# One-hot matmul lookup for the eight 1000-row tables, with the column spreading and the dense layers rescheduled

A Trainium2 kernel in raw Bass, reviewed for correctness before it was run.

## The reference

~~~python
import numpy as np
import jax
import jax.numpy as jnp
def _softmax(x, axis=-1):
    return jax.nn.softmax(x, axis=axis)
def _gelu(x):
    return jax.nn.gelu(x, approximate=True)
def _silu(x):
    return jax.nn.silu(x)
def _sigmoid(x):
    return jax.nn.sigmoid(x)
def _layernorm(x, axis=-1, eps=1e-05):
    m = jnp.mean(x, axis=axis, keepdims=True)
    v = jnp.var(x, axis=axis, keepdims=True)
    return (x - m) / jnp.sqrt(v + eps)
def _scatter_add(tgt, idx, src, axis=0):
    return tgt.at[idx].add(src)
def _segment_sum(src, seg, n):
    return jax.ops.segment_sum(src, seg, n)
kernel_name = 'mk_dlrm_tower_d1_rec_r8_a22263'
def setup_inputs(seed: int=0):
    np.random.seed(seed)
    _w = jnp.asarray
    def _rec_inputs():
        import jax
        import jax.numpy as jnp
        _tk = jax.random.key(seed)
        ids = jnp.stack([jax.random.randint(jax.random.fold_in(_tk, 200 + f), (512,), 0, v, jnp.int32) for f, v in enumerate([1250, 1000, 1250, 125000, 12500, 1000, 12500, 12500, 1250, 1250, 1250, 1000, 12500, 1250, 12500, 1250, 1000, 1000, 1250, 12500, 12500, 12500, 1000, 1250, 1000, 1000])], axis=1)
        tbl_0 = 0.05 * jax.random.normal(jax.random.fold_in(_tk, 500 + 0), (1250, 128), jnp.float32)
        tbl_1 = 0.05 * jax.random.normal(jax.random.fold_in(_tk, 500 + 1), (1000, 128), jnp.float32)
        tbl_2 = 0.05 * jax.random.normal(jax.random.fold_in(_tk, 500 + 2), (1250, 128), jnp.float32)
        tbl_3 = 0.05 * jax.random.normal(jax.random.fold_in(_tk, 500 + 3), (125000, 128), jnp.float32)
        tbl_4 = 0.05 * jax.random.normal(jax.random.fold_in(_tk, 500 + 4), (12500, 128), jnp.float32)
        tbl_5 = 0.05 * jax.random.normal(jax.random.fold_in(_tk, 500 + 5), (1000, 128), jnp.float32)
        tbl_6 = 0.05 * jax.random.normal(jax.random.fold_in(_tk, 500 + 6), (12500, 128), jnp.float32)
        tbl_7 = 0.05 * jax.random.normal(jax.random.fold_in(_tk, 500 + 7), (12500, 128), jnp.float32)
        tbl_8 = 0.05 * jax.random.normal(jax.random.fold_in(_tk, 500 + 8), (1250, 128), jnp.float32)
        tbl_9 = 0.05 * jax.random.normal(jax.random.fold_in(_tk, 500 + 9), (1250, 128), jnp.float32)
        tbl_10 = 0.05 * jax.random.normal(jax.random.fold_in(_tk, 500 + 10), (1250, 128), jnp.float32)
        tbl_11 = 0.05 * jax.random.normal(jax.random.fold_in(_tk, 500 + 11), (1000, 128), jnp.float32)
        tbl_12 = 0.05 * jax.random.normal(jax.random.fold_in(_tk, 500 + 12), (12500, 128), jnp.float32)
        tbl_13 = 0.05 * jax.random.normal(jax.random.fold_in(_tk, 500 + 13), (1250, 128), jnp.float32)
        tbl_14 = 0.05 * jax.random.normal(jax.random.fold_in(_tk, 500 + 14), (12500, 128), jnp.float32)
        tbl_15 = 0.05 * jax.random.normal(jax.random.fold_in(_tk, 500 + 15), (1250, 128), jnp.float32)
        tbl_16 = 0.05 * jax.random.normal(jax.random.fold_in(_tk, 500 + 16), (1000, 128), jnp.float32)
        tbl_17 = 0.05 * jax.random.normal(jax.random.fold_in(_tk, 500 + 17), (1000, 128), jnp.float32)
        tbl_18 = 0.05 * jax.random.normal(jax.random.fold_in(_tk, 500 + 18), (1250, 128), jnp.float32)
        tbl_19 = 0.05 * jax.random.normal(jax.random.fold_in(_tk, 500 + 19), (12500, 128), jnp.float32)
        tbl_20 = 0.05 * jax.random.normal(jax.random.fold_in(_tk, 500 + 20), (12500, 128), jnp.float32)
        tbl_21 = 0.05 * jax.random.normal(jax.random.fold_in(_tk, 500 + 21), (12500, 128), jnp.float32)
        tbl_22 = 0.05 * jax.random.normal(jax.random.fold_in(_tk, 500 + 22), (1000, 128), jnp.float32)
        tbl_23 = 0.05 * jax.random.normal(jax.random.fold_in(_tk, 500 + 23), (1250, 128), jnp.float32)
        tbl_24 = 0.05 * jax.random.normal(jax.random.fold_in(_tk, 500 + 24), (1000, 128), jnp.float32)
        tbl_25 = 0.05 * jax.random.normal(jax.random.fold_in(_tk, 500 + 25), (1000, 128), jnp.float32)
        _rk = jax.random.fold_in(_tk, 7)
        r_dense_features = -0.000520686 + 1.00062 * jax.random.normal(jax.random.fold_in(_rk, 101), (512, 128), jnp.float32)
        W_top1 = 0.0405887 * jax.random.normal(jax.random.fold_in(_tk, 801), (607, 512), jnp.float32)
        W_top2 = 0.0441942 * jax.random.normal(jax.random.fold_in(_tk, 802), (512, 256), jnp.float32)
        W_top3 = 0.0625 * jax.random.normal(jax.random.fold_in(_tk, 803), (256, 1), jnp.float32)
        b_top1 = jnp.zeros((512,), jnp.float32)
        b_top2 = jnp.zeros((256,), jnp.float32)
        return (r_dense_features, ids, tbl_0, tbl_1, tbl_2, tbl_3, tbl_4, tbl_5, tbl_6, tbl_7, tbl_8, tbl_9, tbl_10, tbl_11, tbl_12, tbl_13, tbl_14, tbl_15, tbl_16, tbl_17, tbl_18, tbl_19, tbl_20, tbl_21, tbl_22, tbl_23, tbl_24, tbl_25, W_top1, b_top1, W_top2, b_top2, W_top3)
    r_dense_features, ids, tbl_0, tbl_1, tbl_2, tbl_3, tbl_4, tbl_5, tbl_6, tbl_7, tbl_8, tbl_9, tbl_10, tbl_11, tbl_12, tbl_13, tbl_14, tbl_15, tbl_16, tbl_17, tbl_18, tbl_19, tbl_20, tbl_21, tbl_22, tbl_23, tbl_24, tbl_25, W_top1, b_top1, W_top2, b_top2, W_top3 = _rec_inputs()
    def _L0_rec_setup():
        import jax, jax.numpy as jnp
        import numpy as np
        F = 26
        N = F + 1
        _TRIU_I, _TRIU_J = np.triu_indices(N, k=1)
        key = jax.random.key(seed)
        k1, k2 = jax.random.split(key)
        B, D = (2048, 128)
        dense_features = jax.random.normal(k1, (B, D), dtype=jnp.float32)
        sparse_features = jax.random.normal(k2, (B, F, D), dtype=jnp.float32)
        return {'dense_features': dense_features, 'sparse_features': sparse_features}
    _L0_rec_all = _L0_rec_setup()
    _L0_rec_in = {k: v for k, v in _L0_rec_all.items() if k in ()}
    del _L0_rec_all
    return {'r_dense_features': r_dense_features, 'ids': ids, 'tbl_0': tbl_0, 'tbl_1': tbl_1, 'tbl_2': tbl_2, 'tbl_3': tbl_3, 'tbl_4': tbl_4, 'tbl_5': tbl_5, 'tbl_6': tbl_6, 'tbl_7': tbl_7, 'tbl_8': tbl_8, 'tbl_9': tbl_9, 'tbl_10': tbl_10, 'tbl_11': tbl_11, 'tbl_12': tbl_12, 'tbl_13': tbl_13, 'tbl_14': tbl_14, 'tbl_15': tbl_15, 'tbl_16': tbl_16, 'tbl_17': tbl_17, 'tbl_18': tbl_18, 'tbl_19': tbl_19, 'tbl_20': tbl_20, 'tbl_21': tbl_21, 'tbl_22': tbl_22, 'tbl_23': tbl_23, 'tbl_24': tbl_24, 'tbl_25': tbl_25, 'W_top1': W_top1, 'b_top1': b_top1, 'W_top2': W_top2, 'b_top2': b_top2, 'W_top3': W_top3}
def reference(r_dense_features, ids, tbl_0, tbl_1, tbl_2, tbl_3, tbl_4, tbl_5, tbl_6, tbl_7, tbl_8, tbl_9, tbl_10, tbl_11, tbl_12, tbl_13, tbl_14, tbl_15, tbl_16, tbl_17, tbl_18, tbl_19, tbl_20, tbl_21, tbl_22, tbl_23, tbl_24, tbl_25, W_top1, b_top1, W_top2, b_top2, W_top3):
    import jax
    import jax.numpy as jnp
    def _L0_rec_ref(dense_features, sparse_features):
        import jax, jax.numpy as jnp
        import numpy as np
        F = 26
        N = F + 1
        _TRIU_I, _TRIU_J = np.triu_indices(N, k=1)
        combined = jnp.concatenate([dense_features[:, None, :], sparse_features], axis=1)
        interactions = jnp.einsum('bnd,bmd->bnm', combined, combined)
        interactions_flat = interactions[:, _TRIU_I, _TRIU_J]
        return jnp.concatenate([dense_features, interactions_flat], axis=1)
    e = jnp.stack([tbl_0[ids[:, 0]], tbl_1[ids[:, 1]], tbl_2[ids[:, 2]], tbl_3[ids[:, 3]], tbl_4[ids[:, 4]], tbl_5[ids[:, 5]], tbl_6[ids[:, 6]], tbl_7[ids[:, 7]], tbl_8[ids[:, 8]], tbl_9[ids[:, 9]], tbl_10[ids[:, 10]], tbl_11[ids[:, 11]], tbl_12[ids[:, 12]], tbl_13[ids[:, 13]], tbl_14[ids[:, 14]], tbl_15[ids[:, 15]], tbl_16[ids[:, 16]], tbl_17[ids[:, 17]], tbl_18[ids[:, 18]], tbl_19[ids[:, 19]], tbl_20[ids[:, 20]], tbl_21[ids[:, 21]], tbl_22[ids[:, 22]], tbl_23[ids[:, 23]], tbl_24[ids[:, 24]], tbl_25[ids[:, 25]]], axis=1)
    z = _L0_rec_ref(r_dense_features, e)
    z = z.reshape(z.shape[0], -1)
    h = jnp.concatenate([z, r_dense_features], axis=1)
    h = jnp.maximum(h @ W_top1 + b_top1, 0.0)
    h = jnp.maximum(h @ W_top2 + b_top2, 0.0)
    y = h @ W_top3
    return y
_drawn_inputs = setup_inputs
def setup_inputs(seed=0):
    import zlib
    import numpy as np
    out = dict(_drawn_inputs(seed))
    spreads = {'b_top1': (0.0, 0.1), 'b_top2': (0.0, 0.1)}
    factors = {}
    for name, (base, spread) in spreads.items():
        noise = np.random.default_rng([zlib.crc32(name.encode()), seed]).standard_normal(out[name].shape)
        drawn = base * np.exp(spread * noise) if base else spread * noise
        out[name] = jnp.asarray(drawn.astype(out[name].dtype))
    for name, factor in factors.items():
        out[name] = (out[name] * factor).astype(out[name].dtype)
    return out
~~~

## The kernel before

This version passed the check below.

~~~python
from contextlib import ExitStack
import concourse.bass as bass
from concourse import mybir
F32 = mybir.dt.float32
I32 = mybir.dt.int32
ALU = mybir.AluOpType
ACT = mybir.ActivationFunctionType
P = 128
Q = 32
NQ = P // Q
HALF = Q // 2
FIELDS = 26
N = FIELDS + 1
COLS = N - 1
RUN = -(-COLS // NQ)
GROUPS = [(0, 4), (4, 4), (8, 4), (12, 4), (16, 4), (20, 4), (24, 2), (26, 1)]
OPEN = 1
PER_ENGINE = len(GROUPS) // 2
def quadrant_columns(g):
    return min(RUN, COLS - RUN * g)
def pair_row(c, k):
    return c * N - c * (c + 1) // 2 + k - c - 1
def dlrm(nc, dense, ids, tables, w1, b1, w2, b2, w3, out):
    batch = dense.shape[0]
    tiles = batch // P
    pairs = tiles // 2
    n1, n2 = w1.shape[1], w2.shape[1]
    t1, t2 = n1 // P, n2 // P
    npair = N * (N - 1) // 2
    dense_v = dense.rearrange("(p t) d -> p t d", t=tiles)
    ids_v = ids.rearrange("(p t) f -> p t f", t=tiles)
    ctx = ExitStack()
    with ctx:
        def sb(name, shape, dt=F32):
            return ctx.enter_context(nc.sbuf_tensor(name, shape, dt))
        def bank(name):
            return ctx.enter_context(nc.psum_tensor(name, [P, 512], F32))
        def sem(name):
            return ctx.enter_context(nc.semaphore(name))
        ids_ring = sb("ids_ring", [P, 2, FIELDS], I32)
        rows = sb("rows", [P, 2, N, P])
        vecs = sb("vecs", [P, P, N])
        dense_t = sb("dense_t", [P, P])
        pair_dots = sb("pair_dots", [P, RUN, P])
        w_pair = sb("w_pair", [P, RUN, n1])
        w_dense = sb("w_dense", [P, n1])
        w_again = sb("w_again", [P, n1])
        w2_sb = sb("w2_sb", [P, t1, n2])
        w3_sb = sb("w3_sb", [P, t2])
        b1_sb = sb("b1_sb", [P, t1])
        b2_sb = sb("b2_sb", [P, t2])
        h1 = sb("h1", [P, t1, P])
        h2 = sb("h2", [P, t2, P])
        y_sb = sb("y_sb", [P, tiles])
        ident = sb("ident", [P, P])
        turned = [bank(f"turned{i}") for i in range(2)]
        gram = [bank(f"gram{i}") for i in range(2)]
        acc = [bank(f"acc{i}") for i in range(2)]
        ids_loaded = [sem(f"ids_loaded{s}") for s in range(2)]
        dense_loaded = [sem(f"dense_loaded{s}") for s in range(2)]
        gathered = [[sem(f"gathered{s}_{f}") for f in range(FIELDS)] for s in range(2)]
        weights_cleared = sem("weights_cleared")
        weights_loaded = sem("weights_loaded")
        again_loaded = sem("again_loaded")
        weights_summed = sem("weights_summed")
        tiles_begun = sem("tiles_begun")
        ident_cleared = sem("ident_cleared")
        ident_ready = sem("ident_ready")
        grams_cleared = sem("grams_cleared")
        transposed = [sem(f"transposed{s}") for s in range(2)]
        placed = [sem("placed_by_vector"), sem("placed_by_scalar")]
        gram_done = sem("gram_done")
        spread = [sem("spread_by_scalar"), sem("spread_by_vector")]
        layer1_done = sem("layer1_done")
        relu1 = [sem("relu1_by_scalar"), sem("relu1_by_vector")]
        layer2_done = sem("layer2_done")
        relu2 = [sem("relu2_by_scalar"), sem("relu2_by_vector")]
        layer3_done = sem("layer3_done")
        y_kept = sem("y_kept")
        stored = sem("stored")
        block = ctx.enter_context(nc.Block())
        @block.sync
        def _(sp):
            with sp.Fori(0, pairs) as i:
                for s in range(2):
                    sp.wait_ge(transposed[s], i * len(GROUPS) + OPEN)
                    t = i * 2 + s
                    sp.dma_start(ids_ring[:, s, :], ids_v[:, bass.ds(t, 1), :]).then_inc(ids_loaded[s], 16)
                    sp.dma_start(rows[:, s, 0, :], dense_v[:, bass.ds(t, 1), :]).then_inc(dense_loaded[s], 16)
            sp.wait_ge(y_kept, tiles + OPEN)
            sp.dma_start(out.rearrange("(p t) o -> p (t o)", t=tiles), y_sb[:, :]).then_inc(stored, 16)
            sp.wait_ge(stored, 16)
        @block.gpsimd
        def _(pool):
            pool.memset(ident[:, :], 0.0).then_inc(ident_cleared, 1)
            pool.wait_ge(ident_cleared, 1)
            pool.affine_select(out=ident[:, :], in_=ident[:, :], compare_op=ALU.not_equal, fill=1.0, base=0,
                               pattern=[[-1, P]], channel_multiplier=1).then_inc(ident_ready, 1)
            with pool.Fori(0, pairs) as i:
                for s in range(2):
                    pool.wait_ge(ids_loaded[s], i * 16 + 16)
                    pool.sem_inc(tiles_begun, 1)
                    for f in range(FIELDS):
                        pool.indirect_dma_start(
                            out=rows[:, s, f + 1, :], out_offset=None, in_=tables[f],
                            in_offset=bass.IndirectOffsetOnAxis(ap=ids_ring[:, s, f:f + 1], axis=0),
                        ).then_inc(gathered[s][f], 16)
        def place(eng, copy, e, i, s):
            for m in range(PER_ENGINE):
                first, many = GROUPS[2 * m + e]
                eng.wait_ge(transposed[s], i * len(GROUPS) + OPEN + 2 * m + e + 1)
                src = turned[e][:, 0:many * P].rearrange("d (n p) -> d n p", n=many)
                if first == 0:
                    copy(dense_t[:, :], src[:, 0, :])
                copy(vecs[:, :, first:first + many].rearrange("d p n -> d n p"), src).then_inc(placed[e], 1)
        def spread_half(eng, copy, h, t):
            eng.wait_ge(gram_done, t * 2 + h + 1)
            for q in range(NQ):
                for g in range(NQ):
                    w = quadrant_columns(g)
                    src = gram[h][Q * q:Q * q + Q, 0:HALF * COLS].rearrange("k (p c) -> k c p", c=COLS)
                    last = copy(pair_dots[Q * g:Q * g + Q, 0:w, Q * q + HALF * h:Q * q + HALF * h + HALF],
                                src[:, RUN * g:RUN * g + w, :])
            last.then_inc(spread[h], 1)
        @block.vector
        def _(dve):
            for opened in (placed[0], spread[1], y_kept):
                dve.sem_inc(opened, OPEN)
            dve.memset(w_pair[:, :, :], 0.0).then_inc(weights_cleared, 1)
            for h in range(2):
                dve.memset(gram[h][:, :], 0.0).then_inc(grams_cleared, 1)
            dve.wait_ge(again_loaded, 32)
            dve.tensor_tensor(w_dense[:, :], w_dense[:, :], w_again[:, :], ALU.add).then_inc(weights_summed, 1)
            with dve.Fori(0, pairs) as i:
                for s in range(2):
                    t = i * 2 + s
                    place(dve, dve.tensor_copy, 0, i, s)
                    spread_half(dve, dve.tensor_copy, 1, t)
                    dve.wait_ge(layer1_done, t * 2 + 2)
                    for b in range(t1 // 2):
                        last = dve.tensor_scalar(h1[:, t1 // 2 + b, :], acc[1][:, b * P:(b + 1) * P],
                                                 b1_sb[:, t1 // 2 + b:t1 // 2 + b + 1], 0.0, ALU.add, ALU.max)
                    last.then_inc(relu1[1], 1)
                    dve.wait_ge(layer2_done, t * 2 + 2)
                    dve.tensor_scalar(h2[:, 1, :], acc[1][:, 0:P], b2_sb[:, 1:2], 0.0, ALU.add,
                                      ALU.max).then_inc(relu2[1], 1)
                    dve.wait_ge(layer3_done, t + 1)
                    dve.tensor_copy(y_sb[:, bass.ds(t, 1)], acc[0][:, P:P + 1]).then_inc(y_kept, 1)
        @block.scalar
        def _(act):
            for opened in (placed[1], spread[0]):
                act.sem_inc(opened, OPEN)
            act.dma_start(w_dense[:, :], w1[0:P, :]).then_inc(again_loaded, 16)
            act.dma_start(w_again[:, :], w1[P + npair:P + npair + P, :]).then_inc(again_loaded, 16)
            act.dma_start(b1_sb[:, :], b1.rearrange("(u p) -> p u", p=P), allow_slow_non_contiguous=True).then_inc(weights_loaded, 16)
            act.dma_start(b2_sb[:, :], b2.rearrange("(u p) -> p u", p=P), allow_slow_non_contiguous=True).then_inc(weights_loaded, 16)
            act.dma_start(w3_sb[:, :], w3.rearrange("(u p) o -> p (u o)", p=P), allow_slow_non_contiguous=True).then_inc(weights_loaded, 16)
            act.dma_start(w2_sb[:, :, :], w2.rearrange("(u p) n -> p u n", p=P)).then_inc(weights_loaded, 16)
            act.wait_ge(weights_cleared, 1)
            for c in range(COLS):
                g, j = c // RUN, c % RUN
                r = P + pair_row(c, c + 1)
                act.dma_start(w_pair[Q * g + c + 1:Q * g + N, j, :],
                              w1[r:r + N - 1 - c, :]).then_inc(weights_loaded, 16)
            act.wait_ge(weights_loaded, (4 + COLS) * 16)
            def copy(dst, src):
                return act.activation(dst, src, ACT.Copy)
            with act.Fori(0, pairs) as i:
                for s in range(2):
                    t = i * 2 + s
                    place(act, copy, 1, i, s)
                    spread_half(act, copy, 0, t)
                    act.wait_ge(layer1_done, t * 2 + 1)
                    for b in range(t1 // 2):
                        last = act.activation(h1[:, b, :], acc[0][:, b * P:(b + 1) * P], ACT.Relu,
                                              bias=b1_sb[:, b:b + 1])
                    last.then_inc(relu1[0], 1)
                    act.wait_ge(layer2_done, t * 2 + 1)
                    act.activation(h2[:, 0, :], acc[0][:, 0:P], ACT.Relu,
                                   bias=b2_sb[:, 0:1]).then_inc(relu2[0], 1)
        @block.tensor
        def _(pe):
            for opened in transposed:
                pe.sem_inc(opened, OPEN)
            pe.wait_ge(ident_ready, 1)
            pe.wait_ge(grams_cleared, 2)
            def transposes(i, s, t):
                for n, (first, many) in enumerate(GROUPS):
                    pe.wait_ge(placed[n % 2], t * PER_ENGINE + OPEN + n // 2)
                    for v in range(first, first + many):
                        if v == 0:
                            pe.wait_ge(dense_loaded[s], i * 16 + 16)
                        else:
                            pe.wait_ge(gathered[s][v - 1], i * 16 + 16)
                        last = pe.transpose(turned[n % 2][:, (v - first) * P:(v - first + 1) * P],
                                            rows[:, s, v, :], ident[:, :])
                    last.then_inc(transposed[s], 1)
            def grams(t):
                for e in range(2):
                    pe.wait_ge(placed[e], t * PER_ENGINE + OPEN + PER_ENGINE)
                for h in range(2):
                    pe.wait_ge(spread[h], t + OPEN)
                    for m in range(HALF):
                        for q in range(NQ):
                            p = Q * q + HALF * h + m
                            last = pe.matmul(gram[h][Q * q:Q * q + N, m * COLS:(m + 1) * COLS],
                                             vecs[:, p, :], vecs[:, p, 0:COLS], start=True, stop=True)
                    last.then_inc(gram_done, 1)
            def layers(t):
                for h in range(2):
                    pe.wait_ge(spread[h], t + OPEN + 1)
                pe.wait_ge(y_kept, t + OPEN)
                for u in range(t1):
                    a, col = acc[u // (t1 // 2)], u % (t1 // 2) * P
                    units = slice(u * P, (u + 1) * P)
                    pe.matmul(a[:, col:col + P], w_dense[:, units], dense_t[:, :], start=True, stop=False)
                    for j in range(RUN):
                        k = Q * sum(j < quadrant_columns(g) for g in range(NQ))
                        last = pe.matmul(a[:, col:col + P], w_pair[0:k, j, units], pair_dots[0:k, j, :],
                                         start=False, stop=(j == RUN - 1))
                    if u % (t1 // 2) == t1 // 2 - 1:
                        last.then_inc(layer1_done, 1)
                for e in range(2):
                    pe.wait_ge(relu1[e], t + 1)
                for v in range(t2):
                    for u in range(t1):
                        last = pe.matmul(acc[v][:, 0:P], w2_sb[:, u, v * P:(v + 1) * P], h1[:, u, :],
                                         start=(u == 0), stop=(u == t1 - 1))
                    last.then_inc(layer2_done, 1)
                for e in range(2):
                    pe.wait_ge(relu2[e], t + 1)
                for v in range(t2):
                    last = pe.matmul(acc[0][:, P:P + 1], h2[:, v, :], w3_sb[:, v:v + 1],
                                     start=(v == 0), stop=(v == t2 - 1))
                last.then_inc(layer3_done, 1)
            with pe.Fori(0, pairs) as i:
                for s in range(2):
                    t = i * 2 + s
                    transposes(i, s, t)
                    grams(t)
                    if s == 0:
                        pe.wait_ge(weights_summed, 1)
                        pe.wait_ge(weights_loaded, (4 + COLS) * 16)
                    layers(t)
def kernel(**inputs):
    import numpy as _np
    import concourse.bacc as _bacc
    from concourse.bass_utils import run_bass_kernel_spmd as _run
    nc = _bacc.Bacc("TRN2", target_bir_lowering=False, num_devices=1)
    arrays, args = {}, {}
    for name in inputs:
        a = _np.ascontiguousarray(inputs[name])
        arrays[f"in_{name}_dram"] = a
        args[name] = nc.dram_tensor(f"in_{name}_dram", a.shape, mybir.dt.from_np(a.dtype),
                                    kind="ExternalInput").ap()
    batch = inputs["r_dense_features"].shape[0]
    out = nc.dram_tensor("out_dram", (batch, 1), F32, kind="ExternalOutput").ap()
    dlrm(nc, args["r_dense_features"], args["ids"], [args[f"tbl_{f}"] for f in range(FIELDS)],
         args["W_top1"], args["b_top1"], args["W_top2"], args["b_top2"], args["W_top3"], out)
    r = _run(nc, [arrays], core_ids=[0])
    return r.results[0]["out_dram"]
~~~

## The change

The eight embedding tables with 1000 rows are no longer gathered by indirect DMA. Each is loaded whole as 125 partitions of 8 rows, split into `high` and `low` float32r parts, and multiplied by a one-hot matrix of the ids, so that `found` holds the looked-up rows already transposed for the whole batch. The remaining 18 fields keep the gather and transpose path. Inside the tile loop, both copy engines share each Gram bank by quadrant, the dense matmuls of layer 1 start before the pair dots are ready, and layers 2 and 3 move to their own banks and start on each half as it arrives.

~~~diff
--- before.py
+++ after.py
@@ -1,8 +1,10 @@
 from contextlib import ExitStack
 import concourse.bass as bass
 from concourse import mybir
 F32 = mybir.dt.float32
+F32R = mybir.dt.float32r
+F16 = mybir.dt.float16
 I32 = mybir.dt.int32
 ALU = mybir.AluOpType
 ACT = mybir.ActivationFunctionType
 P = 128
@@ -12,9 +14,13 @@
 FIELDS = 26
 N = FIELDS + 1
 COLS = N - 1
 RUN = -(-COLS // NQ)
-GROUPS = [(0, 4), (4, 4), (8, 4), (12, 4), (16, 4), (20, 4), (24, 2), (26, 1)]
+FOUND = [1, 5, 11, 16, 17, 22, 24, 25]
+CHUNKS = 8
+GROUPS = [(0, 2), (3, 3), (7, 4), (11, 1), (13, 4), (19, 2), (21, 2), (24, 1)]
+PICKED = [(0, 2, 2, 4), (2, 12, 1, 1), (3, 17, 2, 1), (5, 23, 1, 1), (6, 25, 2, 1)]
+GATHERED = [v - 1 for first, many in GROUPS for v in range(first, first + many) if v]
 OPEN = 1
 PER_ENGINE = len(GROUPS) // 2
 def quadrant_columns(g):
     return min(RUN, COLS - RUN * g)
@@ -52,14 +58,41 @@
         h1 = sb("h1", [P, t1, P])
         h2 = sb("h2", [P, t2, P])
         y_sb = sb("y_sb", [P, tiles])
         ident = sb("ident", [P, P])
+        ident16 = sb("ident16", [P, P], F16)
+        height = tables[FOUND[0]].shape[0] // CHUNKS
+        ids_all = sb("ids_all", [P, tiles, FIELDS], I32)
+        ids16 = sb("ids16", [P, tiles, len(FOUND)], F16)
+        row_int = sb("row_int", [P, CHUNKS], I32)
+        row = sb("row", [P, CHUNKS])
+        table = sb("table", [height, 2, CHUNKS * P])
+        high = sb("high", [height, 2, CHUNKS * P], F32R)
+        low = sb("low", [height, 2, CHUNKS * P], F32R)
+        wanted = sb("wanted", [P, 2, batch], F16)
+        onehot = sb("onehot", [height, 2, CHUNKS, batch], F32R)
+        found = sb("found", [P, len(FOUND), batch])
         turned = [bank(f"turned{i}") for i in range(2)]
         gram = [bank(f"gram{i}") for i in range(2)]
         acc = [bank(f"acc{i}") for i in range(2)]
+        top = [bank(f"top{i}") for i in range(2)]
+        spread_ids, picked_rows = acc, top
         ids_loaded = [sem(f"ids_loaded{s}") for s in range(2)]
         dense_loaded = [sem(f"dense_loaded{s}") for s in range(2)]
         gathered = [[sem(f"gathered{s}_{f}") for f in range(FIELDS)] for s in range(2)]
+        all_ids_loaded = sem("all_ids_loaded")
+        ids16_made = sem("ids16_made")
+        rows_numbered = sem("rows_numbered")
+        row_made = sem("row_made")
+        ident16_made = sem("ident16_made")
+        table_loaded = [sem(f"table_loaded{s}") for s in range(2)]
+        ids_spread = sem("ids_spread")
+        wanted_made = sem("wanted_made")
+        high_made = sem("high_made")
+        low_made = sem("low_made")
+        onehot_made = sem("onehot_made")
+        row_picked = sem("row_picked")
+        found_kept = sem("found_kept")
         weights_cleared = sem("weights_cleared")
         weights_loaded = sem("weights_loaded")
         again_loaded = sem("again_loaded")
         weights_summed = sem("weights_summed")
@@ -68,10 +101,11 @@
         ident_ready = sem("ident_ready")
         grams_cleared = sem("grams_cleared")
         transposed = [sem(f"transposed{s}") for s in range(2)]
         placed = [sem("placed_by_vector"), sem("placed_by_scalar")]
+        found_placed = sem("found_placed")
         gram_done = sem("gram_done")
-        spread = [sem("spread_by_scalar"), sem("spread_by_vector")]
+        spread = [sem("spread_by_vector"), sem("spread_by_scalar")]
         layer1_done = sem("layer1_done")
         relu1 = [sem("relu1_by_scalar"), sem("relu1_by_vector")]
         layer2_done = sem("layer2_done")
         relu2 = [sem("relu2_by_scalar"), sem("relu2_by_vector")]
@@ -80,9 +114,21 @@
         stored = sem("stored")
         block = ctx.enter_context(nc.Block())
         @block.sync
         def _(sp):
-            with sp.Fori(0, pairs) as i:
+            sp.dma_start(ids_all[:, :, :], ids.rearrange("(p t) f -> p t f", t=tiles)).then_inc(all_ids_loaded, 16)
+            def load_table(m):
+                if m >= 2:
+                    sp.wait_ge(low_made, m - 1)
+                sp.dma_start(table[:, m % 2, :], tables[FOUND[m]].rearrange("(p c) d -> p (c d)", c=CHUNKS)
+                             ).then_inc(table_loaded[m % 2], 16)
+            load_table(0)
+            for s in range(2):
+                sp.dma_start(ids_ring[:, s, :], ids_v[:, s, :]).then_inc(ids_loaded[s], 16)
+                sp.dma_start(rows[:, s, 0, :], dense_v[:, s, :]).then_inc(dense_loaded[s], 16)
+            for m in range(1, len(FOUND)):
+                load_table(m)
+            with sp.Fori(1, pairs) as i:
                 for s in range(2):
                     sp.wait_ge(transposed[s], i * len(GROUPS) + OPEN)
                     t = i * 2 + s
                     sp.dma_start(ids_ring[:, s, :], ids_v[:, bass.ds(t, 1), :]).then_inc(ids_loaded[s], 16)
@@ -95,13 +141,15 @@
             pool.memset(ident[:, :], 0.0).then_inc(ident_cleared, 1)
             pool.wait_ge(ident_cleared, 1)
             pool.affine_select(out=ident[:, :], in_=ident[:, :], compare_op=ALU.not_equal, fill=1.0, base=0,
                                pattern=[[-1, P]], channel_multiplier=1).then_inc(ident_ready, 1)
+            pool.iota(row_int[:, :], pattern=[[1, CHUNKS]], base=0,
+                      channel_multiplier=CHUNKS).then_inc(rows_numbered, 1)
             with pool.Fori(0, pairs) as i:
                 for s in range(2):
                     pool.wait_ge(ids_loaded[s], i * 16 + 16)
                     pool.sem_inc(tiles_begun, 1)
-                    for f in range(FIELDS):
+                    for f in GATHERED:
                         pool.indirect_dma_start(
                             out=rows[:, s, f + 1, :], out_offset=None, in_=tables[f],
                             in_offset=bass.IndirectOffsetOnAxis(ap=ids_ring[:, s, f:f + 1], axis=0),
                         ).then_inc(gathered[s][f], 16)
@@ -112,44 +160,64 @@
                 src = turned[e][:, 0:many * P].rearrange("d (n p) -> d n p", n=many)
                 if first == 0:
                     copy(dense_t[:, :], src[:, 0, :])
                 copy(vecs[:, :, first:first + many].rearrange("d p n -> d n p"), src).then_inc(placed[e], 1)
-        def spread_half(eng, copy, h, t):
-            eng.wait_ge(gram_done, t * 2 + h + 1)
-            for q in range(NQ):
-                for g in range(NQ):
-                    w = quadrant_columns(g)
+        def spread_columns(eng, copy, e, t):
+            for h in range(2):
+                eng.wait_ge(gram_done, t * 2 + OPEN + h + 1)
+                for q in (2 * e, 2 * e + 1):
                     src = gram[h][Q * q:Q * q + Q, 0:HALF * COLS].rearrange("k (p c) -> k c p", c=COLS)
-                    last = copy(pair_dots[Q * g:Q * g + Q, 0:w, Q * q + HALF * h:Q * q + HALF * h + HALF],
-                                src[:, RUN * g:RUN * g + w, :])
-            last.then_inc(spread[h], 1)
+                    for g in range(NQ):
+                        w = quadrant_columns(g)
+                        last = copy(pair_dots[Q * g:Q * g + Q, 0:w, Q * q + HALF * h:Q * q + HALF * h + HALF],
+                                    src[:, RUN * g:RUN * g + w, :])
+                last.then_inc(spread[e], 1)
         @block.vector
         def _(dve):
-            for opened in (placed[0], spread[1], y_kept):
+            for opened in (placed[0], spread[0], y_kept):
                 dve.sem_inc(opened, OPEN)
             dve.memset(w_pair[:, :, :], 0.0).then_inc(weights_cleared, 1)
             for h in range(2):
                 dve.memset(gram[h][:, :], 0.0).then_inc(grams_cleared, 1)
+            dve.wait_ge(ident_ready, 1)
+            dve.tensor_copy(ident16[:, :], ident[:, :]).then_inc(ident16_made, 1)
+            dve.wait_ge(rows_numbered, 1)
+            dve.tensor_copy(row[:, :], row_int[:, :]).then_inc(row_made, 1)
+            dve.wait_ge(all_ids_loaded, 16)
+            for m, f in enumerate(FOUND):
+                last = dve.tensor_copy(ids16[:, :, m], ids_all[:, :, f])
+            last.then_inc(ids16_made, 1)
+            dve.wait_ge(row_made, 1)
+            for m in range(len(FOUND)):
+                dve.wait_ge(high_made, m + 1)
+                if m >= 2:
+                    dve.wait_ge(row_picked, m - 1)
+                dve.tensor_tensor(low[:, m % 2, :], table[:, m % 2, :], high[:, m % 2, :],
+                                  ALU.subtract).then_inc(low_made, 1)
+                dve.wait_ge(wanted_made, m + 1)
+                for c in range(CHUNKS):
+                    dve.tensor_scalar(onehot[:, m % 2, c, :], wanted[0:height, m % 2, :], row[0:height, c:c + 1],
+                                      None, ALU.is_equal).then_inc(onehot_made, 1)
             dve.wait_ge(again_loaded, 32)
             dve.tensor_tensor(w_dense[:, :], w_dense[:, :], w_again[:, :], ALU.add).then_inc(weights_summed, 1)
             with dve.Fori(0, pairs) as i:
                 for s in range(2):
                     t = i * 2 + s
                     place(dve, dve.tensor_copy, 0, i, s)
-                    spread_half(dve, dve.tensor_copy, 1, t)
+                    spread_columns(dve, dve.tensor_copy, 0, t)
                     dve.wait_ge(layer1_done, t * 2 + 2)
                     for b in range(t1 // 2):
                         last = dve.tensor_scalar(h1[:, t1 // 2 + b, :], acc[1][:, b * P:(b + 1) * P],
                                                  b1_sb[:, t1 // 2 + b:t1 // 2 + b + 1], 0.0, ALU.add, ALU.max)
                     last.then_inc(relu1[1], 1)
                     dve.wait_ge(layer2_done, t * 2 + 2)
-                    dve.tensor_scalar(h2[:, 1, :], acc[1][:, 0:P], b2_sb[:, 1:2], 0.0, ALU.add,
+                    dve.tensor_scalar(h2[:, 1, :], top[1][:, 0:P], b2_sb[:, 1:2], 0.0, ALU.add,
                                       ALU.max).then_inc(relu2[1], 1)
                     dve.wait_ge(layer3_done, t + 1)
-                    dve.tensor_copy(y_sb[:, bass.ds(t, 1)], acc[0][:, P:P + 1]).then_inc(y_kept, 1)
+                    dve.tensor_copy(y_sb[:, bass.ds(t, 1)], top[0][:, P:P + 1]).then_inc(y_kept, 1)
         @block.scalar
         def _(act):
-            for opened in (placed[1], spread[0]):
+            for opened in (placed[1], spread[1]):
                 act.sem_inc(opened, OPEN)
             act.dma_start(w_dense[:, :], w1[0:P, :]).then_inc(again_loaded, 16)
             act.dma_start(w_again[:, :], w1[P + npair:P + npair + P, :]).then_inc(again_loaded, 16)
             act.dma_start(b1_sb[:, :], b1.rearrange("(u p) -> p u", p=P), allow_slow_non_contiguous=True).then_inc(weights_loaded, 16)
@@ -164,27 +232,71 @@
                               w1[r:r + N - 1 - c, :]).then_inc(weights_loaded, 16)
             act.wait_ge(weights_loaded, (4 + COLS) * 16)
             def copy(dst, src):
                 return act.activation(dst, src, ACT.Copy)
+            for m in range(len(FOUND) + 1):
+                if m < len(FOUND):
+                    act.wait_ge(ids_spread, m + 1)
+                    if m >= 2:
+                        act.wait_ge(onehot_made, (m - 1) * CHUNKS)
+                    copy(wanted[:, m % 2, :], spread_ids[m % 2][:, :]).then_inc(wanted_made, 1)
+                    act.wait_ge(table_loaded[m % 2], m // 2 * 16 + 16)
+                    if m >= 2:
+                        act.wait_ge(row_picked, m - 1)
+                    copy(high[:, m % 2, :], table[:, m % 2, :]).then_inc(high_made, 1)
+                if m >= 1:
+                    act.wait_ge(row_picked, m)
+                    copy(found[:, m - 1, :], picked_rows[(m - 1) % 2][:, :]).then_inc(found_kept, 1)
+            act.wait_ge(found_kept, len(FOUND))
             with act.Fori(0, pairs) as i:
                 for s in range(2):
                     t = i * 2 + s
+                    act.wait_ge(gram_done, t * 2 + OPEN)
+                    for m, first, many, step in PICKED:
+                        last = copy(vecs[:, :, first:first + (many - 1) * step + 1:step].rearrange("d p n -> d n p"),
+                                    found[:, m:m + many, bass.ds(t * P, P)])
+                    last.then_inc(found_placed, 1)
                     place(act, copy, 1, i, s)
-                    spread_half(act, copy, 0, t)
+                    spread_columns(act, copy, 1, t)
                     act.wait_ge(layer1_done, t * 2 + 1)
                     for b in range(t1 // 2):
                         last = act.activation(h1[:, b, :], acc[0][:, b * P:(b + 1) * P], ACT.Relu,
                                               bias=b1_sb[:, b:b + 1])
                     last.then_inc(relu1[0], 1)
                     act.wait_ge(layer2_done, t * 2 + 1)
-                    act.activation(h2[:, 0, :], acc[0][:, 0:P], ACT.Relu,
+                    act.activation(h2[:, 0, :], top[0][:, 0:P], ACT.Relu,
                                    bias=b2_sb[:, 0:1]).then_inc(relu2[0], 1)
         @block.tensor
         def _(pe):
-            for opened in transposed:
+            for opened in (*transposed, gram_done):
                 pe.sem_inc(opened, OPEN)
             pe.wait_ge(ident_ready, 1)
             pe.wait_ge(grams_cleared, 2)
+            def spread_id(m):
+                if m >= 2:
+                    pe.wait_ge(wanted_made, m - 1)
+                for t in range(tiles):
+                    last = pe.matmul(spread_ids[m % 2][:, t * P:(t + 1) * P],
+                                     ids16[:, t, m:m + 1].to_broadcast([P, P]), ident16[:, :], start=True, stop=True)
+                last.then_inc(ids_spread, 1)
+            def pick(m):
+                pe.wait_ge(low_made, m + 1)
+                if m >= 2:
+                    pe.wait_ge(found_kept, m - 1)
+                for c in range(CHUNKS):
+                    pe.wait_ge(onehot_made, m * CHUNKS + c + 1)
+                    for n, part in enumerate((high, low)):
+                        last = pe.matmul(picked_rows[m % 2][:, :], part[:, m % 2, c * P:(c + 1) * P],
+                                         onehot[:, m % 2, c, :], start=(c == 0 and n == 0),
+                                         stop=(c == CHUNKS - 1 and n == 1))
+                last.then_inc(row_picked, 1)
+            pe.wait_ge(ident16_made, 1)
+            pe.wait_ge(ids16_made, 1)
+            spread_id(0)
+            for m in range(len(FOUND)):
+                if m + 1 < len(FOUND):
+                    spread_id(m + 1)
+                pick(m)
             def transposes(i, s, t):
                 for n, (first, many) in enumerate(GROUPS):
                     pe.wait_ge(placed[n % 2], t * PER_ENGINE + OPEN + n // 2)
                     for v in range(first, first + many):
@@ -197,41 +309,48 @@
                     last.then_inc(transposed[s], 1)
             def grams(t):
                 for e in range(2):
                     pe.wait_ge(placed[e], t * PER_ENGINE + OPEN + PER_ENGINE)
+                pe.wait_ge(found_placed, t + 1)
                 for h in range(2):
-                    pe.wait_ge(spread[h], t + OPEN)
+                    for e in range(2):
+                        pe.wait_ge(spread[e], t * 2 + OPEN + h)
                     for m in range(HALF):
                         for q in range(NQ):
                             p = Q * q + HALF * h + m
                             last = pe.matmul(gram[h][Q * q:Q * q + N, m * COLS:(m + 1) * COLS],
                                              vecs[:, p, :], vecs[:, p, 0:COLS], start=True, stop=True)
                     last.then_inc(gram_done, 1)
             def layers(t):
-                for h in range(2):
-                    pe.wait_ge(spread[h], t + OPEN + 1)
                 pe.wait_ge(y_kept, t + OPEN)
+                half = t1 // 2
                 for u in range(t1):
-                    a, col = acc[u // (t1 // 2)], u % (t1 // 2) * P
-                    units = slice(u * P, (u + 1) * P)
-                    pe.matmul(a[:, col:col + P], w_dense[:, units], dense_t[:, :], start=True, stop=False)
+                    pe.matmul(acc[u // half][:, u % half * P:(u % half + 1) * P], w_dense[:, u * P:(u + 1) * P],
+                              dense_t[:, :], start=(u % half == 0), stop=False, skip_group_check=True)
+                for e in range(2):
+                    pe.wait_ge(spread[e], t * 2 + OPEN + 2)
+                for u in range(t1):
                     for j in range(RUN):
                         k = Q * sum(j < quadrant_columns(g) for g in range(NQ))
-                        last = pe.matmul(a[:, col:col + P], w_pair[0:k, j, units], pair_dots[0:k, j, :],
-                                         start=False, stop=(j == RUN - 1))
-                    if u % (t1 // 2) == t1 // 2 - 1:
+                        last = pe.matmul(acc[u // half][:, u % half * P:(u % half + 1) * P],
+                                         w_pair[0:k, j, u * P:(u + 1) * P], pair_dots[0:k, j, :],
+                                         start=False, stop=(j == RUN - 1), skip_group_check=True)
+                    if u % half == half - 1:
                         last.then_inc(layer1_done, 1)
-                for e in range(2):
-                    pe.wait_ge(relu1[e], t + 1)
+                def layer2(v, blocks):
+                    for u in blocks:
+                        last = pe.matmul(top[v][:, 0:P], w2_sb[:, u, v * P:(v + 1) * P], h1[:, u, :],
+                                         start=(u == 0), stop=(u == t1 - 1))
+                    return last
+                pe.wait_ge(relu1[0], t + 1)
                 for v in range(t2):
-                    for u in range(t1):
-                        last = pe.matmul(acc[v][:, 0:P], w2_sb[:, u, v * P:(v + 1) * P], h1[:, u, :],
-                                         start=(u == 0), stop=(u == t1 - 1))
-                    last.then_inc(layer2_done, 1)
-                for e in range(2):
-                    pe.wait_ge(relu2[e], t + 1)
+                    layer2(v, range(half))
+                pe.wait_ge(relu1[1], t + 1)
                 for v in range(t2):
-                    last = pe.matmul(acc[0][:, P:P + 1], h2[:, v, :], w3_sb[:, v:v + 1],
+                    layer2(v, range(half, t1)).then_inc(layer2_done, 1)
+                for v in range(t2):
+                    pe.wait_ge(relu2[v], t + 1)
+                    last = pe.matmul(top[0][:, P:P + 1], h2[:, v, :], w3_sb[:, v:v + 1],
                                      start=(v == 0), stop=(v == t2 - 1))
                 last.then_inc(layer3_done, 1)
             with pe.Fori(0, pairs) as i:
                 for s in range(2):
~~~

## The check

The check is the build for the chip, then a run in the instruction-level simulator with its race detector on. The run must end, and the outputs must be finite and agree with the reference within bounds. The ways it can end:

A. it passes
B. a data race: two accesses to the same memory (SBUF, PSUM or DRAM) that nothing orders, a PSUM bank conflict among them
C. a semaphore race: a wait that different increments can meet, or an increment or clear that is not ordered with a wait and can change what the wait sees
D. deadlock or hang: instructions wait on each other for ever, whether the build finds the cycle, the simulator stops, or the run times out
E. NaN or inf turns up in an output or on the way
F. wrong values: finite, but they differ from the reference by more than the check allows
G. a read of memory that was never written or still holds another tile's data, or an access out of bounds
H. the build refuses the kernel: no space, an operand or instruction that the hardware rules do not allow, or a check of the builder such as low-precision accumulation
I. the chip stops the program with an error

## The review, before the run

Sizes: batch 512, `tiles` 4, `pairs` 2, `height` 125.

**Index tables.** `FOUND` names exactly the eight 1000-row fields, so vectors 2, 6, 12, 17, 18, 23, 25, 26. `GROUPS` covers the other 19 vectors in 8 groups. `PICKED` maps `found` 0..7 onto those eight columns; its strided slice is 2:7:4, columns 2 and 6. Every gather in `GATHERED` is waited for by a transpose.

**Lookup layout.** Table row r sits at partition r//8, chunk r%8, and the iota gives 8p+c. `spread_id` puts the id of tile t, partition p at column t*128+p. The main loop reads the same order with `bass.ds(t * P, P)`. Ids up to 999 are exact in fp16.

**Prologue ring, two slots each.**
- `table`: the reload waits `low_made >= m-1`, and `low` follows `high`, so both readers are done.
- `high`: the rewrite waits `row_picked >= m-1`, and the pick itself waited for `low_made`.
- `low` and `onehot`: rewritten after `row_picked >= m-1`.
- `wanted`: rewritten after `onehot_made >= (m-1)*8`.
- `acc` as `spread_ids`: PE waits `wanted_made >= m-1`. `top` as `picked_rows`: PE waits `found_kept >= m-1`.
- Order of progress: PE runs spread 0, spread 1, pick 0. Scalar runs wanted 0, high 0, wanted 1, high 1, found 0. Each wait is met by earlier work, and the step repeats up to m=7, so there is no cycle.
- `table_loaded` never has two loads in flight on one semaphore.

**Handover to the loop.** The last reads of `acc` precede `onehot_made` 64, which `pick(7)` needs. The last reads of `top` precede `relu1[0]` and `found_placed`.

**`vecs`.** Scalar writes picked columns after `gram_done >= 2t+1`. That count is 1 from the opening plus two per finished tile. `grams` waits `found_placed >= t+1` and both `placed`. The two engines write disjoint columns.

**`spread`.** Each engine adds 2 per tile to an opening of 1. `layers` waits 2t+3, which is exact. `grams` waits `t * 2 + OPEN + h`. For h=1 this includes the current tile's first half, stricter than bank reuse needs. The copies of half 0 need only `gram_done >= 2t+2`, already given, so it costs overlap and cannot hang.

**Shared Gram bank.** Vector and Scalar now read the same `gram[h]` at once: partitions 0-63 against 64-127. The Trainium skill's PSUM page puts a collision at bank × 32-partition quadrant and reports different quadrants clean. A checker working by whole bank would object. The writes to `pair_dots` use disjoint columns.

**Layer 1 flags.** Two column blocks are open in one bank. Only u=0 and u=2 carry `start`; u=1 and u=3 rely on the cleared bits of the whole bank and overwrite. This is the first idiom on the PSUM page, with disjoint columns. A `start` on each block would have lost the first block's sum.

**Layers 2 and 3.** The interleaved groups are in separate banks. Layer 3 writes `top[0]` after `relu2[0]`, while Vector may still read `top[1]`. `y_kept >= t+1` guards the next use of `top[0]`.

**Sync loop from 1.** The first loads are hoisted; trip 1 waits `transposed[s] >= 9`, all eight groups of the slot.

**Space.** All 8 PSUM banks are used, SBUF is about 148 KB per partition, and there are fewer than 100 semaphores.

**Numerics and dtypes.** `high`, `low` and `onehot` are all written as float32r by compute engines. The accumulated result is high+low, close to fp32. Only partitions 0..124 are read, all written, so no NaN enters. Remaining build risk is the zero-step fp16 stationary operand and mixed F32/F32R subtraction.

The place that deserves the least trust is the shared `gram[h]` read in `spread_columns`, followed by the start flags of layer 1.

A 82%, B 6%, C 2%, D 2%, E 0.5%, F 3%, G 1%, H 3%, I 0.5%

Forecast: A

## The result

The version passed the check.

## An earlier try

An earlier version of this change failed with a data race:

~~~text
RaceCondition: Single-core race (core 0)
READ(found) without proper synchronization with prior op WRITE(found) which is Activation instruction #55, but this READ is only synchronized with Activation instructions through #54.
Prior Instruction I-542 : ACT Activation wait:S[row_picked]>=7 out=[dt.float32@found_set+3072:[[4096, 128], [1, 512]]] in=[dt.float32@top0_set:[[512, 128], [1, 512]], 0, 1, 0] func=ActivationFunctionType.Copy  update:S[found_kept]++1
Current Instruction I-591 : ACT Activation out=[dt.float32@vecs_set+25:[[3456, 128], [1, 2], [27, 128]]] in=[dt.float32@found_set:R[Activation_tmp_589][[4096, 128], [512, 2], [1, 128]], 0, 1, 0] func=ActivationFunctionType.Copy  update:S[found_placed]++1
~~~

From that version to this one:

~~~diff
--- before.py
+++ after.py
@@ -246,6 +246,7 @@
                 if m >= 1:
                     act.wait_ge(row_picked, m)
                     copy(found[:, m - 1, :], picked_rows[(m - 1) % 2][:, :]).then_inc(found_kept, 1)
+            act.wait_ge(found_kept, len(FOUND))
             with act.Fori(0, pairs) as i:
                 for s in range(2):
                     t = i * 2 + s
~~~

## Which parts matter

Each of these was run through the same check:

- the change without its part at lines 183 to 233 (from `for opened in transposed:`) of the kernel before: deadlocked ("DeadlockException: Deadlock detected! / simulate(): machine quiescent with 22 timeline(s) still parked — deadlock: /   core 0 I-105: parked on SemWait { wait: SyncWait { sync_type: semaphore, id: 100, ant_name: Some("ids_loaded0"), wait_mode: sem_ge_reg, wait_value: None, wait_reg: Some("Pool_tmp_102") }, receive_overhead_ns: 8 }")

## Why

**`found`, the place an earlier try decides.** Scalar writes `found` eight times in the prologue and reads it in the tile loop, both on the same engine. Without `act.wait_ge(found_kept, len(FOUND))` the detector reported a race.

The reported write waited `row_picked>=7` and starts at element 3072, which is row 6 at 512 elements a row. The reported read is the entry `(6, 25, 2, 1)` of `PICKED`, which takes rows 6 and 7.

The printed code shows why only the tail was exposed. Before `pick(7)`, PE waits `found_kept` at 6, which covers rows 0 to 5. Scalar's last wait in the earlier prologue, `row_picked` at 8, inherits that, and also the `high` copy for m=7 through `high_made` and `low_made`. The copy of row 6 comes after that `high` copy in Scalar's code, so nothing on the chain covers it.

The loop's first wait, `gram_done` at `t * 2 + OPEN`, asks for 1 at t=0. PE's opening increment already gives that, so it orders nothing about `found`. With the added wait, all eight increments have arrived before the first read, and `found` is never written again.

**The same rule elsewhere.** Vector writes `row` and later reads it for `onehot`. `dve.wait_ge(row_made, 1)` stands between them. Dropping it was not run.

**The prologue depends on the new PE code.** In the run that keeps the old PE program, PE has no `spread_id`. Scalar waits on `ids_spread`, so `high_made` stays 0. Vector waits on that, so `low_made` stays 0.

Sync issues the two hoisted id loads, then stops in `load_table(2)` at `low_made` 1, before its loop. Pool can finish trip 0 from the hoisted loads. It then waits for `ids_loaded[0]` at 32, whose load stands in Sync's loop. PE stops at its third group, which needs `placed[0]` at 2 from Vector's loop. The message names the `ids_loaded0` wait; the rest is read from the code.

**Ring slots.** `table`, `high`, `low`, `onehot`, `wanted` and both PSUM pairs are rewritten two tables later. Each rewrite waits on the last reader's semaphore, for example `act.wait_ge(onehot_made, (m - 1) * CHUNKS)` before `wanted`. For `table`, a bound one lower would let the load overtake a reader. Scalar's waits before `wanted` and `high` are also covered by its own `act.wait_ge(row_picked, m)` one iteration earlier, so a lower bound there would not by itself expose a reader. Not run.

**Layer 1.** Two column blocks are open in each `acc` bank. With `start=(u % half == 0)`, only the first clears the bank's written-bits, and the second overwrites where they are clear. A start on every block would clear the first block's bits. Its first `w_pair` matmul would then overwrite the dense term, giving finite wrong sums. Not run.

**Gram banks.** Both copy engines read `gram[h]`, Vector on partitions 0–63 and Scalar on 64–127. PE waits for both through `pe.wait_ge(spread[e], t * 2 + OPEN + h)` before writing the bank again. At h=1 this also asks for the current tile's half 0. Its copies need only `gram_done` at 2t+2, which PE has already given, so it cannot hang.

**Lookup values.** Ids below 1000 are exact in fp16, `8p+c` matches the `(p c)` table layout, and only 125 written partitions are read. `low` holds what `high` dropped, and both go into one sum. Using `high` alone was not run, so the need for `low` at this tolerance is not settled.

## On a chip

The Trainium skill's PSUM page reports reads by two engines in different quadrants of one bank as clean on trn2, which is what `spread_columns` relies on. Nothing shown measures how closely the float32r `high` and `low` parts reproduce fp32 on silicon, nor the fp16 stationary operand broadcast with `to_broadcast`.

## The review in hindsight

The forecast was right. What carried it was the slot-by-slot pass over the prologue rings and the start-flag reasoning for layer 1, the first done with the actual wait values.

There is a real gap. Under "Handover to the loop" the review checked `acc` and `top` but not `found`, the buffer that carries the prologue's result into the loop. It discussed `found` for its layout and column order, and named its copy in the order of progress. It never quoted `act.wait_ge(found_kept, len(FOUND))`, the single line whose absence made the earlier try fail.

The need was visible in the code. Scalar writes and reads `found`, PE's waits on `found_kept` stop at 6, and the first `gram_done` wait is met by the opening increment. The review put its least trust in the shared `gram[h]` read, which the PSUM page already covers.

## What to carry to other kernels

When a prologue fills a buffer that the same engine later reads, look for a wait on the writer's own completion count; the run without it was reported as a race. Ring-slot waits can stop short of the last writes, so count how far they reach, and do not credit a loop wait whose first trip is met by an opening increment. When several column blocks of one PSUM bank accumulate at once, check that only the first matmul in each bank and quadrant carries the start flag and that the blocks use disjoint columns, since the skill's PSUM page says it clears the bits of the whole bank in the quadrants written.
